# A change to a kernel

A Trainium2 kernel in raw Bass. Each change is traced through the code before it is run; then its result is given, and at the end why.

## The inputs

From the reference program:

~~~python
kernel_name = 'mk_cond_resid_d2_seqx_r2_710a6b'
~~~

The reference program's inputs, by name, type and shape:

~~~text
x: float32 [8, 512, 512]
cond_1024: float32 [8, 512]
mask_Bx1x1xS_ff0: float32 [8, 1, 1, 512]
L0_cond_c_attn_w: float32 [512, 1536]
L0_cond_c_attn_b: float32 [1536]
L0_cond_c_proj_w: float32 [512, 512]
L0_cond_c_proj_b: float32 [512]
L0_cond_uk_w: float32 [512, 512]
L0_cond_uk_b: float32 [512]
L0_cond_uv_w: float32 [512, 512]
L0_cond_uv_b: float32 [512]
L1_cond_Wx: float32 [512, 512]
L1_cond_Wh: float32 [512, 512]
L1_cond_b: float32 [512]
~~~

## The kernel

This version passes the check below. Parts that the changes do not touch are left out, as marked.

~~~python
from contextlib import ExitStack
import concourse.bass as bass
from concourse import mybir
P = 128
Q = 32
B = 8
S = 512
D = 512
H = 16
DH = D // H
C = D // P
HC = H // C
BLOCKS = S // P
PAIRS = B // 2
TRIPS = BLOCKS * PAIRS
UNITS = 2 * H
HEADS = TRIPS * UNITS
GROUPS = HEADS // HC
STEPS = S // (BLOCKS * PAIRS)
HALF = STEPS // 2
OUTS = S // HALF
SCALE = DH ** -0.5
ROOT = DH ** 0.5
BANK = 512
PROBS = 4
TURNED = 6
TILES = 2
VTILES = 3
TURN_LAG = 4
PV_LAG = 10
F32 = mybir.dt.float32
F32R = mybir.dt.float32r
ALU = mybir.AluOpType
ACT = mybir.ActivationFunctionType
AX = mybir.AxisListType
WEIGHT_LOADS = 16 * 2
SETUP_LOADS = 16 * 11
LAGS = {
    "DVE": {"xsplit": 0.7, "q": 0.7, "k": 0.7, "v": 0.2, "imgscore": 0.2, "score": 0.2, "turn": 0.2, "imgprob": 0.0,
            "total": 0.5, "norm": 0.2, "attnlow": 0.9, "proj": 0.2, "step": 0.1, "out": 0.2},
    "ACT": {"xsplit": 0.0, "q": 0.2, "k": 0.2, "score": 0.8, "turn": 0.2, "imgprob": 0.2, "imgturn": 0.2,
            "rowturn": 0.2, "norm": 0.6, "wx": 0.2, "x1n": 0.2, "step": 0.7},
    "POOL": {"mskload": 0.0, "keep": 0.2, "vstore": 1.0, "x1n": 0.8, "finished": 0.0, "out": 1.0},
    "SP": {"xload": 0.8, "vimgload": 0.9, "q": 1.3, "k": 1.3, "kqload": 1.4, "vload": 0.5},
}
DENSE_KINDS = ("q", "k", "v", "imgscore", "imgturn", "rowturn", "proj", "wx", "x1n", "out")
def block_of(g):
    return g // PAIRS
def main_order():
    out, seen, loads = [], set(), [("kqload", group, 0, 0.0) for group in range(TILES)]
    loads += [("vload", group, 0, 0.0) for group in range(VTILES)]
    def emit(events):
        for event in events:
            out.append(event)
            seen.add(event[:3])
            for load in list(loads):
                trip, k = divmod(load[1], 8)
                if (("k", trip, k % C) if load[0] == "kqload" else ("vstore", trip, k // C)) in seen:
                    out.append(load)
                    loads.remove(load)
    def chunk(g, c):
        return [("q", g, c, 1.5), ("k", g, c, 1.5), ("imgscore", g, c, 0.5)]
    def values(g, e):
        return [("v", g, 2 * e, 1.5), ("v", g, 2 * e + 1, 1.5), ("vstore", g, e, 0.0)]
    def begin(g):
        return [("xsplit", g, k, 0.0) for k in range(2)]
    def finish(g):
        last = "keep" if block_of(g) == BLOCKS - 1 else "wx"
        return ([("proj", g, c, 1.5) for c in range(C)] + [("xload", g + 2, 0, 0.0)] * (g + 2 < TRIPS)
                + [("x1n", g, e, 0.55) for e in range(2)]
                + [(last, g, c, 1.8 * (last == "wx")) for c in range(C)] + [("finished", g, 0, 0.0)])
    emit([("xload", 0, 0, 0.0), ("xload", 1, 0, 0.0), ("mskload", 0, 0, 0.0), ("mskload", 0, 1, 0.0),
          ("vimgload", 0, 0, 0.0), ("vimgload", 0, 1, 0.0)] + begin(0) + chunk(0, 0) + chunk(0, 1) + chunk(0, 2))
    side, until = [], 0
    for u in range(HEADS + 2 * H):
        g, h = divmod(u, UNITS)
        block, h2 = divmod(u, H)
        if h == 0 and g < TRIPS:
            side, until = values(g, 0) + chunk(g, 3) + values(g, 1), 9
        if h == 10:
            side, until = [], UNITS - 1
            if 0 < g <= TRIPS:
                side += finish(g - 1)
            if g + 1 < TRIPS:
                at = max(len(side) - 3, 0)
                side[at:at] = begin(g + 1)
                side += chunk(g + 1, 0) + chunk(g + 1, 1) + chunk(g + 1, 2)
        if h2 == 8 and 0 < block <= 2 * TRIPS:
            emit([("norm", block - 1, 0, 0.9)])
            if block + 1 < 2 * TRIPS:
                emit([("vimgload", (block + 1) // 2, (block + 1) % 2, 0.0)])
        if h2 == 9 and 0 < block <= 2 * TRIPS:
            emit([("attnlow", block - 1, 0, 0.0)])
        if u >= PV_LAG and (u - PV_LAG) % HC == 0 and u - PV_LAG < HEADS:
            v = (u - PV_LAG) // HC
            if v + VTILES < GROUPS:
                loads.append(("vload", v + VTILES, 0, 0.0))
            emit([("pv", v, 0, 0.1 + 0.213 * (block_of(v // 8) + 1))])
        if TURN_LAG <= u < HEADS + TURN_LAG:
            v = u - TURN_LAG
            emit([("turn", v, 0, 0.05 + 0.11 * (block_of(v // UNITS) + 1))])
        if u < HEADS:
            if u % HC == HC - 1 and u // HC + TILES < GROUPS:
                loads.append(("kqload", u // HC + TILES, 0, 0.0))
            emit([("score", u, 0, max(0.11, 0.053 * (block_of(g) + 1)) + 0.1)])
            if h2 == 15 and block + 2 < 2 * TRIPS:
                emit([("mskload", (block + 2) // 2, block % 2, 0.0)])
        if 0 < block <= 2 * TRIPS:
            emit({1: [("imgprob", block - 1, 0, 0.0)], 2: [("total", block - 1, 0, 0.0)],
                  4: [("imgturn", block - 1, 0, 0.15)], 5: [("rowturn", block - 1, 0, 0.5)]}.get(h2, []))
        take = len(side) if g >= TRIPS or h >= until else -(-len(side) // (until + 1 - h))
        emit(side[:take])
        side = side[take:]
    return out
def order():
    main = main_order()
    ends = {g: n for n, (kind, g, _, _) in enumerate(main) if kind == "finished"}
    begins = {}
    for n, (kind, g, _, _) in enumerate(main):
        if kind in ("wx", "keep"):
            begins.setdefault(g, n)
    place = {}
    for b in range(BLOCKS - 1):
        first, last = ends[(b + 1) * PAIRS - 1] + 1, begins[(b + 2) * PAIRS - 1]
        whole = sum(w for *_, w in main[first:last])
        done, n = 0.0, 0
        for at in range(first, last):
            done += main[at][3]
            while n < P and (done >= whole * (n + 0.5) / P
                             or at + 1 == begins.get((b + 1) * PAIRS + n // STEPS)):
                place.setdefault(at, []).append(b * P + n)
                n += 1
        assert n == P
    plan = {name: [] for name in ("PE", "DVE", "ACT", "POOL", "SP")}
    clock = 0.0
    def put(kind, g, i, w):
        nonlocal clock
        plan["PE"].append((len(plan["PE"]), kind, g, i))
        clock += w
        for name, lags in LAGS.items():
            if kind in lags:
                plan[name].append((clock + lags[kind], kind, g, i))
    def step(t):
        put("step", t, 0, 1.05)
        if t % HALF == 1 and t > HALF:
            put("out", t // HALF - 1, 0, 0.5)
    for at, (kind, g, i, w) in enumerate(main):
        put(kind, g, i, w)
        for t in place.get(at, []):
            step(t)
    put("tail", 0, 0, 4.0)
    for t in range((BLOCKS - 1) * P, S):
        step(t)
        clock += 1.2
    put("out", OUTS - 1, 0, 0.5)
    return {name: [event[1:] for event in sorted(plan[name], key=lambda event: event[0])] for name in plan}
def attention_recurrence(nc, x, cond, mask, w_qkv, b_qk, b_v, w_proj, b_proj, uk_w, uk_b, uv_w, uv_b,
                         w_x, w_h, b_h, ident_in, causal_in, headmask_in, out):
    ORDER = order()
    JOB = {}
    for kind, g, i in ORDER["PE"]:
        if kind in DENSE_KINDS:
            JOB[kind, g, i] = len(JOB)
    with ExitStack() as ctx:
        def sb(name, shape, dt=F32):
            return ctx.enter_context(nc.sbuf_tensor(name, shape, dt))
        def sem(name):
            return ctx.enter_context(nc.semaphore(name))
        wqkv_hi = sb("wqkv_hi", [P, C, 3 * D], F32R)
        wqkv_lo = sb("wqkv_lo", [P, C, 3 * D], F32R)
        wproj_hi = sb("wproj_hi", [P, C, D], F32R)
        wproj_lo = sb("wproj_lo", [P, C, D], F32R)
        wx = sb("wx", [P, C, D])
        wh = sb("wh", [P, C, D])
        bqk = sb("bqk", [P, 2, C])
        bv = sb("bv", [P, D])
        bproj = sb("bproj", [P, C])
        bx = sb("bx", [P, C])
# ... lines 179 to 181 left out
        xin = sb("xin", [P, 2, C, 2 * P])
        xT_hi = sb("xT_hi", [P, C, 2 * P], F32R)
        xT_lo = sb("xT_lo", [P, C, 2 * P], F32R)
        qs_hi = sb("qs_hi", [P, 2, 2 * P], F32R)
        qs_lo = sb("qs_lo", [P, 2, 2 * P], F32R)
# ... lines 187 to 209 left out
        pre = sb("pre", [P, C, Q])
        hist = sb("hist", [P, 2, C, B, HALF])
        x1out = sb("x1out", [P, D])
        imgT = sb("imgT", [P, C, B])
        dense = [ctx.enter_context(nc.psum_tensor(f"dense{i}", [P, BANK], F32)) for i in range(2)]
        scores = [ctx.enter_context(nc.psum_tensor(f"scores{i}", [P, BANK], F32)) for i in range(2)]
        turned = [ctx.enter_context(nc.psum_tensor(f"turned{i}", [P, BANK], F32)) for i in range(2)]
        pv = ctx.enter_context(nc.psum_tensor("pv", [P, BANK], F32))
        rec = ctx.enter_context(nc.psum_tensor("rec", [P, BANK], F32))
        vnew = vbuf[:, 0:2 * D].rearrange("p (e d) -> p e d", e=2)
        vtile = [vbuf[:, 2 * D + n * BLOCKS * P:2 * D + (n + 1) * BLOCKS * P].rearrange("p (n d) -> p n d", d=P)
                 for n in range(VTILES)]
        rinvx = x1nat[:, 0, :].rearrange("p (h q) -> p h q", h=H)
        rbc = x1nat[:, 1, :].rearrange("p (c q) -> p c q", c=C)
        spare = probsT[:].rearrange("p a n -> p (a n)")
        uk_raw = spare[:, 0:C * D].rearrange("p (o d) -> p o d", o=C)
        uv_raw = vbuf[:, 0:C * D].rearrange("p (o d) -> p o d", o=C)
        headmask = spare[:, C * D:(C + 1) * D]
        vimg_all = spare[:, (C + 1) * D:(C + 2) * D]
# ... lines 229 to 242 left out
        kq_dram = nc.dram_tensor("kq_dram", [3, PAIRS, P, C, 2, P + S], F32, kind="Internal").ap()
        v_dram = nc.dram_tensor("v_dram", [B, S, D], F32, kind="Internal").ap()
        vimg_dram = nc.dram_tensor("vimg_dram", [B, H, D], F32, kind="Internal").ap()
        x1_dram = nc.dram_tensor("x1_dram", [B, S, D], F32, kind="Internal").ap()
# ... lines 247 to 264 left out
        mask_ready = sem("mask_ready")
        q_high = sem("q_high")
        k_high = sem("k_high")
        q_stored = [sem(f"q_stored{i}") for i in range(2)]
        k_stored = [sem(f"k_stored{i}") for i in range(2)]
        tile_loaded = [sem(f"tile_loaded{i}") for i in range(TILES)]
        v_stored = [sem(f"v_stored{e}") for e in range(2)]
        v_loaded = [sem(f"v_loaded{i}") for i in range(VTILES)]
        dense_ready = sem("dense_ready")
        dense_copied = [sem(f"dense_copied{i}") for i in range(2)]
        scores_ready = sem("scores_ready")
        shifted_ready = sem("shifted_ready")
        probs_ready = sem("probs_ready")
        turned_ready = sem("turned_ready")
        turned_copied = [sem(f"turned_copied{i}") for i in range(2)]
        pv_done = sem("pv_done")
        dimg_ready = sem("dimg_ready")
        pimg_ready = sem("pimg_ready")
        total_ready = sem("total_ready")
# ... lines 284 to 294 left out
        x1out_loaded = sem("x1out_loaded")
        rec_ready = sem("rec_ready")
        rec_turned = sem("rec_turned")
        pre_ready = sem("pre_ready")
        h_ready = sem("h_ready")
        out_stored = sem("out_stored")
        def folded(ap):
            return ap.rearrange("p (j f c) -> p f j c", j=C, f=C)
        def bank(kind, g, i):
            return dense[JOB[kind, g, i] % 2]
        def copied(kind, g, i):
            return dense_copied[JOB[kind, g, i] % 2]
        def wait_bank(eng, kind, g, i):
            n = JOB[kind, g, i]
            if n > 1:
                eng.wait_ge(dense_copied[n % 2], n // 2)
        def wait_dense(eng, kind, g, i):
            eng.wait_ge(dense_ready, JOB[kind, g, i] + 1)
        def wait_copied(eng, kind, g, i):
            n = JOB[kind, g, i]
            eng.wait_ge(dense_copied[n % 2], n // 2 + 1)
        def heads_tile(group):
            n = P + P * (block_of(group // 8) + 1)
            return kq_tiles[:, group % TILES, 0:HC * n].rearrange("p (j n) -> p j n", j=HC)
        def rec_bank(t):
            return scores[0] if t >= (BLOCKS - 1) * P and t % 2 == 0 else rec
        def split_product(out, hi, lo, moving_hi, moving_lo, first, last):
            pe = nc.tensor
            pe.matmul(out, hi, moving_hi, start=first, stop=False)
            pe.matmul(out, hi, moving_lo, start=False, stop=False)
            return pe.matmul(out, lo, moving_hi, start=False, stop=last)
        def halves(e):
            return [(slice(None), slice(C // 2 * k, C // 2 * (k + 1)), slice(P * e, P * e + P)) for k in range(2)]
        block = ctx.enter_context(nc.Block())
        @block.sync
        def _(sp):
            for tile, a in ((ident[:], ident_in), (cond_sb, cond), (ukb[:], uk_b), (headmask, headmask_in),
                            (bv[:], uv_b.rearrange("(a n) -> a n", a=1).broadcast_to([P, D])),
                            (bqk[:], b_qk), (bproj[:], b_proj), (bx[:], b_h), (causal[:], causal_in),
                            (uk_raw, uk_w), (uv_raw, uv_w)):
                sp.dma_start(tile, a).then_inc(setup_loaded, 16)
            for i in range(2 * C):
                f, half = divmod(i, 2)
                sp.dma_start(raw_qkv[i], w_qkv[:, f, W2 * half:W2 * (half + 1)]).then_inc(qkv_loaded[i], 16)
            sp.wait_ge(setup_turned, 2 * C)
            for c in range(C):
                sp.dma_start(raw_proj[c], w_proj[:, c, :]).then_inc(proj_loaded, 16)
            for kind, g, i in ORDER["SP"]:
# ... lines 343 to 378 left out
                elif kind == "vload":
                    trip, k = divmod(g, 8)
                    p, r = divmod(trip, PAIRS)
                    e, c = divmod(k, C)
                    sp.wait_ge(v_stored[e], 16 * (trip + 1))
                    if g >= VTILES:
                        sp.wait_ge(pv_done, g - VTILES + 1)
# ... lines 386 to 389 left out
        def _(pool):
            pool.wait_ge(image_ready, 2)
            pool.dma_start(vimg_dram.rearrange("b h d -> (b h) d"), vimg_heads).then_inc(vimg_stored, 16)
            pool.dma_start(bv[:], b_v.rearrange("(a n) -> a n", a=1).broadcast_to([P, D])).then_inc(bv_loaded, 16)
            for tile, w in ((wx, w_x), (wh, w_h)):
                pool.dma_start(tile[:], w).then_inc(weights_loaded, 16)
            pool.wait_ge(setup_loaded, SETUP_LOADS)
            def load_x1(o):
                b, at = divmod(o * HALF, P)
                pool.wait_ge(x1_stored, 32 * PAIRS * (b + 1))
                if o:
                    pool.wait_ge(out_stored, 16 * o)
                pool.dma_start(x1out[:], x1_dram[:, P * b + at:P * b + at + HALF, :]).then_inc(x1out_loaded, 16)
            for kind, g, i in ORDER["POOL"]:
                p, r = divmod(g, PAIRS)
                if kind == "mskload":
                    if g == 0:
                        pool.wait_ge(low_ready, 2 * C)
                    else:
                        pool.wait_ge(shifted_ready, UNITS * (g - 1) + H * (i + 1))
                    pool.dma_start(msk[:, i, 0:P * (p + 1)], mask[2 * r + i, 0, 0:1, 0:P * (p + 1)]
                                   .broadcast_to([P, P * (p + 1)])).then_inc(msk_loaded[i], 16)
                    pool.wait_ge(msk_loaded[i], 16 * (g + 1))
                    pool.tensor_scalar(msk[:, i, 0:P * (p + 1)], msk[:, i, 0:P * (p + 1)], ROOT, None,
                                       ALU.mult).then_inc(mask_scaled, 1)
                    pool.wait_ge(mask_scaled, 2 * g + i + 1)
                    pool.tensor_tensor(msk[:, i, P * p:P * (p + 1)], msk[:, i, P * p:P * (p + 1)],
                                       causal[:], ALU.add).then_inc(mask_ready, 1)
                elif kind == "keep":
                    wait_copied(pool, "proj", g, C - 2)
                    wait_copied(pool, "proj", g, C - 1)
                    if i == 0:
                        pool.wait_ge(pre_ready, STEPS * (g - PAIRS + 1))
                    pool.tensor_copy(x1kept[:, :, r, :, i, :, :],
                                     x1T[:, i, :].rearrange("p (e a k t) -> p a k e t", e=2, a=PAIRS, k=2)
                                     ).then_inc(x1_kept, 1)
                elif kind == "vstore":
                    for n in range(2):
                        wait_copied(pool, "v", g, 2 * i + n)
                    pool.dma_start(v_dram[2 * r + i, P * p:P * p + P, :], vnew[:, i, :]).then_inc(v_stored[i], 16)
                elif kind == "x1n":
                    wait_copied(pool, "x1n", g, i)
                    pool.dma_start(x1_dram[2 * r + i, P * p:P * p + P, :], x1nat[:, i, :]).then_inc(x1_stored, 16)
                elif kind == "finished" and g == PAIRS - 1:
                    load_x1(0)
                elif kind == "out":
                    wait_copied(pool, "out", g, 0)
                    pool.dma_start(out[:, g * HALF:(g + 1) * HALF, :], x1out[:]).then_inc(out_stored, 16)
                    if g + 1 < OUTS:
                        load_x1(g + 1)
            pool.wait_ge(out_stored, 16 * OUTS)
            for e in range(2):
                pool.wait_ge(v_stored[e], 16 * TRIPS)
            pool.wait_ge(x1_stored, 32 * TRIPS)
            pool.wait_ge(vimg_stored, 16)
        @block.scalar
        def _(act):
            for i in range(2 * C):
                f, half = divmod(i, 2)
                act.wait_ge(qkv_loaded[i], 16)
                act.copy(wqkv_hi[:, f, W2 * half:W2 * (half + 1)], raw_qkv[i]).then_inc(high_ready, 1)
            act.wait_ge(setup_loaded, SETUP_LOADS)
            act.wait_ge(proj_loaded, 16 * C)
            for c in range(C):
                act.copy(wproj_hi[:, c, :], raw_proj[c]).then_inc(high_ready, 1)
            for kind, g, i in ORDER["ACT"]:
                p, r = divmod(g, PAIRS)
                if kind == "xsplit":
                    act.wait_ge(x_loaded[g % 2][i], 16 * (g // 2 + 1))
                    if g:
                        wait_dense(act, "v", g - 1, 3)
                    act.copy(xT_hi[:, 2 * i:2 * i + 2, :], xin[:, g % 2, 2 * i:2 * i + 2, :]).then_inc(xT_high, 1)
                elif kind in ("q", "k"):
                    wait_dense(act, kind, g, i)
                    n = 2 * g + i // 2
                    if kind == "q":
                        hi, t, stored, high = qs_hi, 0, q_stored, q_high
                        if g or i > 1:
                            wait_dense(act, "imgscore", *((g, i - 2) if i > 1 else (g - 1, i + 2)))
                    else:
                        hi, t, stored, high = ks_hi, 1, k_stored, k_high
                    if n:
                        act.wait_ge(stored[i % 2], 48 * n)
                    act.activation(hi[:, i % 2, :], bank(kind, g, i)[:, 0:2 * P], ACT.Identity,
                                   bias=bqk[:, t, i:i + 1]).then_inc(high, 1)
                elif kind == "score":
                    trip, u = divmod(g, UNITS)
                    n = P * (block_of(trip) + 1)
                    e, h = divmod(u, H)
                    act.wait_ge(shifted_ready, g + 1)
                    act.activation(probs[:, g % PROBS, 0:n], probs[:, g % PROBS, 0:n], ACT.Exp, scale=-1.0,
                                   bias=nmax[:, e, h:h + 1], accum_out=rowsum[:, e, h:h + 1]).then_inc(probs_ready, 1)
                elif kind == "turn" and g % 2:
                    n = P * (block_of(g // UNITS) + 1)
                    act.wait_ge(turned_ready, g + 1)
# ... lines 485 to 491 left out
                elif kind == "imgturn":
                    wait_dense(act, kind, g, 0)
                    if g:
                        act.wait_ge(attn_summed, g)
                    act.copy(pimgT[:], bank(kind, g, 0)[0:H, 0:P]).then_inc(copied(kind, g, 0), 1)
                elif kind == "rowturn":
                    wait_dense(act, kind, g, 0)
                    act.copy(x1nat[:, 1, :], bank(kind, g, 0)[:, :]).then_inc(copied(kind, g, 0), 1)
                elif kind == "norm":
                    for k, mine in enumerate(halves(g % 2)):
                        act.wait_ge(attn_ready, 2 * g + k + 1)
                        act.copy(attnT_hi[mine], x1T[mine]).then_inc(attn_high, 1)
                elif kind == "wx":
                    wait_dense(act, kind, g, i)
# ... lines 506 to 522 left out
        def _(dve):
            def split_qkv(i):
                f, half = divmod(i, 2)
                part = slice(W2 * half, W2 * (half + 1))
                dve.wait_ge(high_ready, i + 1)
                dve.tensor_tensor(wqkv_lo[:, f, part], raw_qkv[i], wqkv_hi[:, f, part].bitcast(F32), ALU.subtract
                                  ).then_inc(low_ready, 1)
            dve.memset(rec[:], 0.0).then_inc(zeroed, 1)
            dve.memset(kimg[:], 0.0).then_inc(zeroed, 1)
            dve.wait_ge(zeroed, 2)
            for e, banks in ((0, scores + turned), (1, dense + [pv, scores[1]])):
                for f in range(C):
                    dve.wait_ge(setup_turned, e * C + f + 1)
                    dve.tensor_copy(image_w[e][:, f, :], banks[f][:, :]).then_inc(setup_copied, 1)
            dve.wait_ge(setup_turned, 2 * C + 1)
            dve.tensor_copy(imgT[:], scores[0][:, 0:C * B].rearrange("p (f b) -> p f b", f=C)).then_inc(setup_copied, 1)
# ... lines 539 to 545 left out
            for j in range(HC):
                rows = slice(Q * j, Q * j + Q)
                dve.tensor_tensor(kimg[rows, :, :, j], scores[1][rows, 0:C * B].rearrange("p (c b) -> p c b", c=C),
                                  ukb[rows, :].unsqueeze(2).broadcast_to([Q, C, B]), ALU.add).then_inc(kimg_ready, 1)
            dve.wait_ge(kimg_ready, HC)
            dve.tensor_scalar(kimg[:], kimg[:], -SCALE, None, ALU.mult).then_inc(kimg_ready, 1)
# ... lines 552 to 558 left out
            dve.wait_ge(setup_product, 2)
            dve.tensor_tensor(vimg_all, turned[0][:, :], bv[:], ALU.add).then_inc(image_ready, 1)
            dve.wait_ge(image_ready, 1)
            dve.tensor_tensor(vimg_heads, vimg_all, headmask, ALU.mult).then_inc(image_ready, 1)
            for c in range(C):
                dve.wait_ge(high_ready, 2 * C + c + 1)
                dve.tensor_tensor(wproj_lo[:, c, :], raw_proj[c], wproj_hi[:, c, :].bitcast(F32), ALU.subtract
                                  ).then_inc(low_ready, 1)
            def set_out(r, half):
                dve.tensor_copy(x1step[:, half].rearrange("p f b t -> p f (b t)")
                                .rearrange("p f (g u) -> p g f u", g=PAIRS),
                                x1kept[:, r, :, half].rearrange("p g f e t -> p g f (e t)")
                                ).then_inc(x1_set_out, 1)
            for kind, g, i in ORDER["DVE"]:
                p, r = divmod(g, PAIRS)
                if kind == "xsplit":
                    half = slice(2 * i, 2 * i + 2)
                    dve.wait_ge(xT_high, 2 * g + i + 1)
                    dve.tensor_tensor(xT_lo[:, half, :], xin[:, g % 2, half, :], xT_hi[:, half, :].bitcast(F32), ALU.subtract
                                      ).then_inc(xT_low, 1)
                elif kind in ("q", "k"):
                    high, hi, lo, t = (q_high, qs_hi, qs_lo, 0) if kind == "q" else (k_high, ks_hi, ks_lo, 1)
                    dve.wait_ge(high, C * g + i + 1)
                    dve.scalar_tensor_tensor(out=lo[:, i % 2, :], in0=bank(kind, g, i)[:, 0:2 * P],
                                             scalar=bqk[:, t, i:i + 1], in1=hi[:, i % 2, :].bitcast(F32),
                                             op0=ALU.add, op1=ALU.subtract).then_inc(copied(kind, g, i), 1)
                elif kind == "v":
                    wait_dense(dve, kind, g, i)
                    e, half = divmod(i, 2)
                    if half == 0:
                        dve.wait_ge(bv_loaded, 16)
                        if g:
                            dve.wait_ge(v_stored[e], 16 * g)
                    cols = slice(half * D // 2, (half + 1) * D // 2)
                    dve.tensor_tensor(vnew[:, e, cols], bank(kind, g, i)[:, 0:D // 2], bv[:, cols], ALU.add
                                      ).then_inc(copied(kind, g, i), 1)
                elif kind == "imgscore":
                    wait_dense(dve, kind, g, i)
                    dve.tensor_reduce(nimg[:, g % 2, :, HC * i:HC * i + HC],
                                      bank(kind, g, i)[:, 0:4 * HC].rearrange("p (e k j) -> p e j k", e=2, k=2),
                                      AX.X, ALU.add).then_inc(copied(kind, g, i), 1)
                elif kind == "score":
                    trip, u = divmod(g, UNITS)
                    n = P * (block_of(trip) + 1)
                    e, h = divmod(u, H)
                    dve.wait_ge(scores_ready, g + 1)
                    if g >= PROBS:
# ... lines 606 to 610 left out
                    dve.tensor_tensor_reduce(out=probs[:, g % PROBS, 0:n], in0=scores[g % 2][:, 0:n],
                                             in1=msk[:, e, 0:n], scale=-SCALE, scalar=nimg[:, trip % 2, e, h:h + 1],
                                             op0=ALU.add, op1=ALU.min, accum_out=nmax[:, e, h:h + 1]
                                             ).then_inc(shifted_ready, 1)
                elif kind == "turn" and g % 2 == 0:
                    n = P * (block_of(g // UNITS) + 1)
                    dve.wait_ge(turned_ready, g + 1)
# ... lines 618 to 624 left out
                elif kind == "total":
                    e = g % 2
                    dve.wait_ge(pimg_ready, g + 1)
                    dve.wait_ge(probs_ready, H * (g + 1))
                    dve.tensor_tensor(total[:, e, :], rowsum[:, e, :], pimg[:, e, :], ALU.add).then_inc(total_ready, 1)
                    dve.wait_ge(total_ready, g + 1)
                    dve.reciprocal(rinv[:, e, :], total[:, e, :]).then_inc(recip_ready, 1)
# ... lines 632 to 637 left out
                elif kind == "norm":
                    dve.wait_ge(attn_summed, g + 1)
                    wait_copied(dve, "rowturn", g, 0)
                    if g > 1 and g % 2 == 0:
                        trip = g // 2 - 1
                        if block_of(trip) == BLOCKS - 1:
                            wait_dense(dve, "x1n", trip, 1)
                            dve.wait_ge(x1_kept, C * (trip - (BLOCKS - 1) * PAIRS + 1))
                        else:
# ... lines 647 to 661 left out
                elif kind == "step":
                    b, s = divmod(g, P)
                    r, s = divmod(s, STEPS)
                    if g == (BLOCKS - 1) * P:
                        dve.wait_ge(x1_kept, C * PAIRS)
                        for e in range(2):
                            dve.wait_ge(v_stored[e], 16 * TRIPS)
                    elif g % P == 0:
                        for c in (C - 2, C - 1):
# ... lines 671 to 676 left out
                    if b == BLOCKS - 1:
                        dve.tensor_tensor(pre[:, :, 0:B], pre[:, :, 0:B],
                                          bx[:].unsqueeze(2).broadcast_to([P, C, B]), ALU.add).then_inc(pre_ready, 1)
                        if s == 0:
                            set_out(r, 1)
                    else:
                        cells = xw[:, :, r, :, :, s] if b % 2 == 0 else xw[:, r, :, :, :, s]
                        sums = pre[:, :, 0:B].rearrange("p f (b e) -> p f b e", e=2)
                        dve.tensor_tensor(sums, sums, cells.rearrange("p a f e -> p f a e"), ALU.add).then_inc(pre_ready, 1)
                elif kind == "out":
                    wait_dense(dve, kind, g, 0)
                    dve.wait_ge(x1out_loaded, 16 * (g + 1))
                    dve.tensor_tensor(folded(x1out[:]),
                                      bank(kind, g, 0)[:, :].rearrange("p (f j c) -> p f j c", f=C, j=C),
                                      folded(x1out[:]), ALU.add).then_inc(copied(kind, g, 0), 1)
        @block.tensor
        def _(pe):
# ... lines 694 to 720 left out
            for kind, g, i in ORDER["PE"]:
                if kind in DENSE_KINDS:
                    wait_bank(pe, kind, g, i)
                    d = bank(kind, g, i)
                if kind in ("q", "k"):
                    if (kind, g, i) == ("q", 0, 0):
                        pe.wait_ge(low_ready, 2 * C)
                    w0 = D * (kind == "k") + P * i
                    for f in range(C):
                        if kind == "q" and i == 0 and f % 2 == 0:
                            pe.wait_ge(xT_low, 2 * g + f // 2 + 1)
                        last = split_product(d[:, 0:2 * P], wqkv_hi[:, f, w0:w0 + P], wqkv_lo[:, f, w0:w0 + P],
                                             xT_hi[:, f, :], xT_lo[:, f, :], f == 0, f == C - 1)
                    last.then_inc(dense_ready, 1)
                elif kind == "v":
                    e, half = divmod(i, 2)
                    w0 = 2 * D + half * D // 2
                    for f in range(C):
                        last = split_product(d[:, 0:D // 2], xT_hi[:, f, P * e:P * e + P], xT_lo[:, f, P * e:P * e + P],
                                             wqkv_hi[:, f, w0:w0 + D // 2], wqkv_lo[:, f, w0:w0 + D // 2],
                                             f == 0, f == C - 1)
                    last.then_inc(dense_ready, 1)
                elif kind == "imgscore":
                    wait_copied(pe, "q", g, i)
                    r = g % PAIRS
                    for e in range(2):
                        at, mine = 2 * HC * e, slice(P * e, P * e + P)
                        pe.matmul(d[:, at:at + 2 * HC], qs_hi[:, i % 2, mine], kimgx[:, i, 2 * r + e, :],
                                  start=True, stop=False)
                        last = pe.matmul(d[:, at:at + HC], qs_lo[:, i % 2, mine], kimgx[:, i, 2 * r + e, 0:HC],
                                         start=False, stop=True)
                    last.then_inc(dense_ready, 1)
                elif kind == "score":
                    trip, u = divmod(g, UNITS)
                    n = P * (block_of(trip) + 1)
                    group, j = divmod(g, HC)
                    if j == 0:
                        pe.wait_ge(tile_loaded[group % TILES], 48 * (group // TILES + 1))
# ... lines 759 to 785 left out
                elif kind == "imgturn":
                    pe.wait_ge(pimg_ready, g + 1)
                    pe.transpose(d[0:H, 0:P], pimg[:, g % 2, :], ident[:]).then_inc(dense_ready, 1)
                elif kind == "rowturn":
                    pe.wait_ge(rinv_ready, g + 1)
                    for c in range(C):
                        last = pe.transpose(d[:, P * c:P * c + P],
                                            rinvx[:, HC * c:HC * c + HC, :].rearrange("p j q -> p (j q)"), ident[:])
                    last.then_inc(dense_ready, 1)
                elif kind == "norm":
                    wait_copied(pe, "imgturn", g, 0)
# ... lines 797 to 801 left out
                elif kind == "proj":
# ... lines 803 to 806 left out
                    for c in range(C):
                        last = split_product(d[:, 0:2 * P], wproj_hi[:, c, P * i:P * i + P],
                                             wproj_lo[:, c, P * i:P * i + P], attnT_hi[:, c, :],
                                             attnT_lo[:, c, :], c == 0, c == C - 1)
                    last.then_inc(dense_ready, 1)
                elif kind == "wx":
                    if i == 0:
                        pe.wait_ge(weights_loaded, WEIGHT_LOADS)
                    for f in range(C):
                        last = pe.matmul(d[:, 0:2 * P], wx[:, f, P * i:P * i + P], x1T[:, f, :],
                                         start=f == 0, stop=f == C - 1)
                    last.then_inc(dense_ready, 1)
                elif kind == "x1n":
                    if i == 0:
                        wait_copied(pe, "proj", g, C - 2)
                        wait_copied(pe, "proj", g, C - 1)
                    for f in range(C):
                        last = pe.transpose(d[:, P * f:P * f + P], x1T[:, f, P * i:P * i + P], ident[:])
                    last.then_inc(dense_ready, 1)
                elif kind == "step":
                    before = (g - 1) % STEPS
                    d = rec_bank(g)
                    tail = g >= (BLOCKS - 1) * P
                    if tail:
                        half = g // HALF % 2
                        if g % HALF == 0:
                            pe.wait_ge(x1_set_out, g // HALF - (BLOCKS - 1) * P // HALF + 1)
                        pe.wait_ge(rec_turned, g - 1)
                        for f in range(C):
                            for j in range(C):
                                pe.matmul(d[Q * j:Q * j + B, 0:P], x1step[:, half, f, :, g % HALF],
                                          wx[:, f, :].rearrange("p (a j c) -> p a j c", a=C, j=C)[:, :, j, :],
                                          start=f == 0, stop=False)
                    elif g == 0:
                        pe.wait_ge(weights_loaded, WEIGHT_LOADS)
                    pe.wait_ge(h_ready, g + 1)
                    for f in range(C):
                        for j in range(C):
                            last = pe.matmul(d[Q * j:Q * j + B, 0:P], hist[:, before // HALF, f, :, before % HALF],
                                             wh[:, f, P * j:P * j + P], start=f == 0 and not tail, stop=f == C - 1)
                    last.then_inc(rec_ready, 1)
                elif kind == "out":
                    pe.wait_ge(h_ready, (g + 1) * HALF + 1)
                    for f in range(C):
                        last = pe.transpose(d[:, P * f:P * f + P],
                                            hist[:, g % 2, f, :, :].rearrange("p b s -> p (b s)"), ident[:])
                    last.then_inc(dense_ready, 1)
def kernel(x, cond_1024, mask_Bx1x1xS_ff0, L0_cond_c_attn_w, L0_cond_c_attn_b, L0_cond_c_proj_w,
           L0_cond_c_proj_b, L0_cond_uk_w, L0_cond_uk_b, L0_cond_uv_w, L0_cond_uv_b, L1_cond_Wx,
# ... lines 856 to 866 left out
    def folded(a, axis):
        axis %= a.ndim
        cut = a.reshape(a.shape[:axis] + (C, C, Q) + a.shape[axis + 1:])
        return np.swapaxes(cut, axis, axis + 1).reshape(a.shape)
    def chunked(a):
        return np.swapaxes(a.reshape((C, P) + a.shape[1:]), 0, 1)
# ... lines 873 to 888 left out
    aps = {name: nc.dram_tensor(name, a.shape, mybir.dt.from_np(a.dtype), kind="ExternalInput").ap()
           for name, a in arrays.items()}
    out = nc.dram_tensor("out", (B, S, D), F32, kind="ExternalOutput").ap()
# ... lines 892 to 894 left out
~~~

## The check

Each version is built for the chip and then run in the instruction-level simulator with its race detector on. The run must end, and the outputs must be finite and agree with the reference within bounds. A version can fail by a data race, a semaphore race, a deadlock, NaN or inf, wrong values, a read of memory that it has not written, or a refusal by the build. The simulator fills memory that was never written with NaN and refuses most reads of bytes that still belong to an earlier tile.

## Change 1, to the kernel above

~~~diff
--- before.py
+++ after.py
@@ -40,7 +40,7 @@
             "total": 0.5, "norm": 0.2, "attnlow": 0.9, "proj": 0.2, "step": 0.1, "out": 0.2},
     "ACT": {"xsplit": 0.0, "q": 0.2, "k": 0.2, "score": 0.8, "turn": 0.2, "imgprob": 0.2, "imgturn": 0.2,
             "rowturn": 0.2, "norm": 0.6, "wx": 0.2, "x1n": 0.2, "step": 0.7},
-    "POOL": {"mskload": 0.0, "keep": 0.2, "vstore": 1.0, "x1n": 0.8, "finished": 0.0, "out": 1.0},
+    "POOL": {"mskload": 0.9, "mskscale": 1.0, "keep": 0.2, "vstore": 1.0, "x1n": 0.8, "finished": 0.0, "out": 1.0},
     "SP": {"xload": 0.8, "vimgload": 0.9, "q": 1.3, "k": 1.3, "kqload": 1.4, "vload": 0.5},
 }
 DENSE_KINDS = ("q", "k", "v", "imgscore", "imgturn", "rowturn", "proj", "wx", "x1n", "out")
@@ -61,7 +61,7 @@
     def chunk(g, c):
         return [("q", g, c, 1.5), ("k", g, c, 1.5), ("imgscore", g, c, 0.5)]
     def values(g, e):
-        return [("v", g, 2 * e, 1.5), ("v", g, 2 * e + 1, 1.5), ("vstore", g, e, 0.0)]
+        return [("v", g, e, 2.7), ("vstore", g, e, 0.0)]
     def begin(g):
         return [("xsplit", g, k, 0.0) for k in range(2)]
     def finish(g):
@@ -69,7 +69,7 @@
         return ([("proj", g, c, 1.5) for c in range(C)] + [("xload", g + 2, 0, 0.0)] * (g + 2 < TRIPS)
                 + [("x1n", g, e, 0.55) for e in range(2)]
                 + [(last, g, c, 1.8 * (last == "wx")) for c in range(C)] + [("finished", g, 0, 0.0)])
-    emit([("xload", 0, 0, 0.0), ("xload", 1, 0, 0.0), ("mskload", 0, 0, 0.0), ("mskload", 0, 1, 0.0),
+    emit([("xload", 0, 0, 0.0), ("xload", 1, 0, 0.0), ("mskload", 0, 0, 0.0), ("mskload", 0, 1, 0.0), ("mskscale", 0, 0, 0.0), ("mskscale", 0, 1, 0.0),
           ("vimgload", 0, 0, 0.0), ("vimgload", 0, 1, 0.0)] + begin(0) + chunk(0, 0) + chunk(0, 1) + chunk(0, 2))
     side, until = [], 0
     for u in range(HEADS + 2 * H):
@@ -91,6 +91,8 @@
                 emit([("vimgload", (block + 1) // 2, (block + 1) % 2, 0.0)])
         if h2 == 9 and 0 < block <= 2 * TRIPS:
             emit([("attnlow", block - 1, 0, 0.0)])
+            if block + 1 < 2 * TRIPS:
+                emit([("mskscale", (block + 1) // 2, (block + 1) % 2, 0.0)])
         if u >= PV_LAG and (u - PV_LAG) % HC == 0 and u - PV_LAG < HEADS:
             v = (u - PV_LAG) // HC
             if v + VTILES < GROUPS:
@@ -157,10 +159,16 @@
 def attention_recurrence(nc, x, cond, mask, w_qkv, b_qk, b_v, w_proj, b_proj, uk_w, uk_b, uv_w, uv_b,
                          w_x, w_h, b_h, ident_in, causal_in, headmask_in, out):
     ORDER = order()
-    JOB = {}
+    JOB, DONE, uses, turn = {}, {}, [0, 0, 0], 0
     for kind, g, i in ORDER["PE"]:
         if kind in DENSE_KINDS:
-            JOB[kind, g, i] = len(JOB)
+            n = turn % (2 if ("step", 0, 0) in JOB else 3)
+            JOB[kind, g, i] = n, uses[n]
+            uses[n] += 1
+            turn += 1
+            DONE[kind, g, i] = turn
+        elif (kind, g) == ("step", 0):
+            JOB[kind, g, i] = 2, uses[2]
     with ExitStack() as ctx:
         def sb(name, shape, dt=F32):
             return ctx.enter_context(nc.sbuf_tensor(name, shape, dt))
@@ -216,6 +224,7 @@
         turned = [ctx.enter_context(nc.psum_tensor(f"turned{i}", [P, BANK], F32)) for i in range(2)]
         pv = ctx.enter_context(nc.psum_tensor("pv", [P, BANK], F32))
         rec = ctx.enter_context(nc.psum_tensor("rec", [P, BANK], F32))
+        banks = dense + [rec]
         vnew = vbuf[:, 0:2 * D].rearrange("p (e d) -> p e d", e=2)
         vtile = [vbuf[:, 2 * D + n * BLOCKS * P:2 * D + (n + 1) * BLOCKS * P].rearrange("p (n d) -> p n d", d=P)
                  for n in range(VTILES)]
@@ -271,7 +280,7 @@
         v_stored = [sem(f"v_stored{e}") for e in range(2)]
         v_loaded = [sem(f"v_loaded{i}") for i in range(VTILES)]
         dense_ready = sem("dense_ready")
-        dense_copied = [sem(f"dense_copied{i}") for i in range(2)]
+        dense_copied = [sem(f"dense_copied{i}") for i in range(3)]
         scores_ready = sem("scores_ready")
         shifted_ready = sem("shifted_ready")
         probs_ready = sem("probs_ready")
@@ -301,18 +310,18 @@
         def folded(ap):
             return ap.rearrange("p (j f c) -> p f j c", j=C, f=C)
         def bank(kind, g, i):
-            return dense[JOB[kind, g, i] % 2]
+            return banks[JOB[kind, g, i][0]]
         def copied(kind, g, i):
-            return dense_copied[JOB[kind, g, i] % 2]
+            return dense_copied[JOB[kind, g, i][0]]
         def wait_bank(eng, kind, g, i):
-            n = JOB[kind, g, i]
-            if n > 1:
-                eng.wait_ge(dense_copied[n % 2], n // 2)
+            n, before = JOB[kind, g, i]
+            if before:
+                eng.wait_ge(dense_copied[n], before)
         def wait_dense(eng, kind, g, i):
-            eng.wait_ge(dense_ready, JOB[kind, g, i] + 1)
+            eng.wait_ge(dense_ready, DONE[kind, g, i])
         def wait_copied(eng, kind, g, i):
-            n = JOB[kind, g, i]
-            eng.wait_ge(dense_copied[n % 2], n // 2 + 1)
+            n, before = JOB[kind, g, i]
+            eng.wait_ge(dense_copied[n], before + 1)
         def heads_tile(group):
             n = P + P * (block_of(group // 8) + 1)
             return kq_tiles[:, group % TILES, 0:HC * n].rearrange("p (j n) -> p j n", j=HC)
@@ -409,6 +418,7 @@
                         pool.wait_ge(shifted_ready, UNITS * (g - 1) + H * (i + 1))
                     pool.dma_start(msk[:, i, 0:P * (p + 1)], mask[2 * r + i, 0, 0:1, 0:P * (p + 1)]
                                    .broadcast_to([P, P * (p + 1)])).then_inc(msk_loaded[i], 16)
+                elif kind == "mskscale":
                     pool.wait_ge(msk_loaded[i], 16 * (g + 1))
                     pool.tensor_scalar(msk[:, i, 0:P * (p + 1)], msk[:, i, 0:P * (p + 1)], ROOT, None,
                                        ALU.mult).then_inc(mask_scaled, 1)
@@ -424,8 +434,7 @@
                                      x1T[:, i, :].rearrange("p (e a k t) -> p a k e t", e=2, a=PAIRS, k=2)
                                      ).then_inc(x1_kept, 1)
                 elif kind == "vstore":
-                    for n in range(2):
-                        wait_copied(pool, "v", g, 2 * i + n)
+                    wait_copied(pool, "v", g, i)
                     pool.dma_start(v_dram[2 * r + i, P * p:P * p + P, :], vnew[:, i, :]).then_inc(v_stored[i], 16)
                 elif kind == "x1n":
                     wait_copied(pool, "x1n", g, i)
@@ -457,7 +466,7 @@
                 if kind == "xsplit":
                     act.wait_ge(x_loaded[g % 2][i], 16 * (g // 2 + 1))
                     if g:
-                        wait_dense(act, "v", g - 1, 3)
+                        wait_dense(act, "v", g - 1, 1)
                     act.copy(xT_hi[:, 2 * i:2 * i + 2, :], xin[:, g % 2, 2 * i:2 * i + 2, :]).then_inc(xT_high, 1)
                 elif kind in ("q", "k"):
                     wait_dense(act, kind, g, i)
@@ -584,13 +593,11 @@
                                              op0=ALU.add, op1=ALU.subtract).then_inc(copied(kind, g, i), 1)
                 elif kind == "v":
                     wait_dense(dve, kind, g, i)
-                    e, half = divmod(i, 2)
-                    if half == 0:
+                    if g == 0:
                         dve.wait_ge(bv_loaded, 16)
-                        if g:
-                            dve.wait_ge(v_stored[e], 16 * g)
-                    cols = slice(half * D // 2, (half + 1) * D // 2)
-                    dve.tensor_tensor(vnew[:, e, cols], bank(kind, g, i)[:, 0:D // 2], bv[:, cols], ALU.add
+                    else:
+                        dve.wait_ge(v_stored[i], 16 * g)
+                    dve.tensor_tensor(vnew[:, i, :], bank(kind, g, i)[:, :], bv[:], ALU.add
                                       ).then_inc(copied(kind, g, i), 1)
                 elif kind == "imgscore":
                     wait_dense(dve, kind, g, i)
@@ -733,11 +740,10 @@
                                              xT_hi[:, f, :], xT_lo[:, f, :], f == 0, f == C - 1)
                     last.then_inc(dense_ready, 1)
                 elif kind == "v":
-                    e, half = divmod(i, 2)
-                    w0 = 2 * D + half * D // 2
+                    mine = slice(P * i, P * i + P)
                     for f in range(C):
-                        last = split_product(d[:, 0:D // 2], xT_hi[:, f, P * e:P * e + P], xT_lo[:, f, P * e:P * e + P],
-                                             wqkv_hi[:, f, w0:w0 + D // 2], wqkv_lo[:, f, w0:w0 + D // 2],
+                        last = split_product(d[:, :], xT_hi[:, f, mine], xT_lo[:, f, mine],
+                                             wqkv_hi[:, f, 2 * D:3 * D], wqkv_lo[:, f, 2 * D:3 * D],
                                              f == 0, f == C - 1)
                     last.then_inc(dense_ready, 1)
                 elif kind == "imgscore":
@@ -839,6 +845,7 @@
                                           start=f == 0, stop=False)
                     elif g == 0:
                         pe.wait_ge(weights_loaded, WEIGHT_LOADS)
+                        wait_bank(pe, "step", 0, 0)
                     pe.wait_ge(h_ready, g + 1)
                     for f in range(C):
                         for j in range(C):
~~~

### Trace

1. The diff, in order.
 - `LAGS["POOL"]`: `mskload` goes to 0.9, and a new kind `mskscale` has 1.0.
 - `values`: one `v` per e (weight 2.7), then `vstore`.
 - `emit`: scales for (0,0) and (0,1) at the start, later ones at `h2 == 9`.
 - `JOB`/`DONE`: (bank, earlier uses), modulo 3 until step 0, then modulo 2. `("step",0,0)` holds `2, uses[2]`.
 - `banks = dense + [rec]`, three `dense_copied` semaphores, and rewritten helpers.
 - Pool: mask scaling split off, and `vstore` waits once. ACT: `xsplit` waits for `v` 1.
 - DVE and PE: `v` is 512 columns wide. PE step 0 gains `wait_bank`.

2. Bank arithmetic. Jobs 0, 1, 2, 3 take banks 0, 1, 2, 0 with counts 0, 0, 0, 1. Job 3 waits `dense_copied[0] >= 1`. `DONE` is 1, 2, 3, 4, matching the single `dense_ready` stream of PE. After step 0, `turn % 2` picks only banks 0 and 1. Whatever the alternation, `uses[n]` counts that bank's earlier jobs, so the modulus change cannot misnumber a wait.

3. Can increments from ACT and DVE on one `dense_copied[n]` be confused? PE starts a job on bank n only after every earlier user's increment, and the next increment needs `dense_ready` of that job. Increments on one semaphore therefore form a chain. For q and k, DVE increments after waiting `q_high`/`k_high`, so ACT's read is also finished. This closes, bank collision included.

4. First use of `rec`. It is job 2, `("imgscore",0,0)`. `dve.memset(rec[:], 0.0)` is followed by `dve.wait_ge(zeroed, 2)` before DVE's setup copies and splits, and PE waits `low_ready >= 2 * C` at q 0. The memset is complete before. PE lines 694 to 720 are left out, but they are earlier on PE.

5. Last dense use of `rec`. Step 0 runs `wait_bank(pe, "step", 0, 0)`, which is `dense_copied[2] >= uses[2]`: all users drained. Can that consumer sit behind DVE step 0 in its own queue? The largest dense lag on DVE is 0.7. Step 0 adds 1.05 and then 0.1, so its key is at least 1.15 past the job. On ACT, dense lags are 0.2 against 1.05 + 0.7. The consumer comes first, so no cycle arises.

6. Does the loss of zeros in `rec` matter? Steps write rows `Q*j : Q*j+B`, 8 of each 32. The other 24 rows now hold finite dense results. The printed uses take `pre[:, :, 0:B]`. The transposing line is left out, but the tail already uses `scores[0]` this way with old score rows in it. Matmuls for the four j values are in different quadrants, and the Trainium skill's PSUM page makes the start flag clear a bank per quadrant, so the four groups stay independent.

7. Code waiting on only proj `C - 2` and `C - 1` formerly covered both semaphores. Is a third job left uncovered?
 - PE `x1n` needs proj 0 to 3. Issuing job m implies all jobs up to m−3 are copied. proj 1 is at most m−3, and 2 and 3 are waited for explicitly. Covered.
 - Pool `keep` occurs only for trips 12 to 15, in modulo 2.
 - DVE step 0 reads `xw` filled by `wx` of trip 3. In trip 4 the side list has 23 entries from h=10: two each at h=10 and 11, then one. wx0 lands at h=15, wx1 at 16, wx2 at 19. At h=20 imgturn precedes wx3, and rowturn is at 21, then `finished`. Numbering wx0 as n: wx1 n+1, wx2 n+2, imgturn n+3, wx3 n+4, rowturn n+5.
 - imgturn reused wx0's bank, so PE waited for its copy; wx3 did the same for wx1. Step 0 lies after `finished` on PE. The DVE waits cover wx2 and wx3, and its dependence on PE's step covers wx0 and wx1. The step's own wait lines (671 to 676) are partly left out, but it cannot read the PE result without one.

8. `v`. Output `[128,512]` fp32 is 2048 bytes, exactly one bank, and the moving width is 512, the limit on the Trainium skill's tensor page. All twelve matmuls target one region, with start only at f=0 and stop at the end. Weights `2*D:3*D` are columns 1024 to 1535 of 1536. Each e has one DVE write of `vnew[:, i, :]`, covering both former halves.

9. `v` buffers. At g=0 both adds follow `bv_loaded >= 16`, because i=0 waits as well as i=1. At g=5 each waits `v_stored[i] >= 80`, five stores of 16. At g=15 it is 240. Pool's single `wait_copied` names the only write. PE's overwrite partner `xT_hi` is released by `wait_dense("v", g-1, 1)`. The order is v0, chunk 3, v1, so v1 is the last reader of xT. `DONE` of v1 exceeds those of q, k in chunk 3. `xT_lo` follows `xT_high`.

10. Mask. Load for block b+2 is emitted at `h2 == 15` of block b, and scale at `h2 == 9` of block b+1, naming the same (trip, half).
 - Block 0 loads (1,0); block 1 scales (1,0).
 - Block 29 loads (15,1); block 30 scales (15,1). Block 31 emits neither.
 - `mask_scaled` thresholds run 1, 2, 3 to 32 in the emission order, and `mask_ready` follows.

 At the start, keys are 0.9 for both loads and 1.0 for both scales, so loads precede. The DMA is awaited through `msk_loaded[i]` before the multiply, and the add waits on `mask_scaled`.

11. Could Pool's new order deadlock? The load waits for shifted heads of block b, emitted before it, and DVE's key is +0.2 against +0.9. The scale precedes the first score of b+2 by seven heads. `keep` entries fall at h=15 to 20, away from scale points 9 and 25, and depend on steps already placed. The side list of 7 entries from h=0 ends at h=6, before the next one at 10. SP's `vload` (+0.5) waits for `vstore`; DVE's add needs only the previous trip's store. No cycle shows.

12. Weighing. A third bank removes one job of back-pressure. The printed buffers have their own waits: `qs_hi` on imgscore, `ks_hi` on stores, `pimgT` on `attn_summed`, `vnew` on stores. ACT's `x1n` lines and the `rinvx` writes are left out, a small remainder of risk. The riskiest access is step 0's write into `rec` after dense use, closed by `wait_bank(pe, "step", 0, 0)`. The `xw` read is next, closed by the imgturn and wx3 bank reuse. The forecast is a pass.

Verdict before the run: it passes the check (chance of passing: 86 in 100).

### Result

The version passed the check. It also gave the right result on a Trainium2 chip.

## Why change 1 passed

A near version deadlocked:

~~~text
DeadlockException: Deadlock detected!
simulate(): machine quiescent with 50 timeline(s) still parked — deadlock:
  core 0 I-119: parked on SemWait { wait: SyncWait { sync_type: semaphore, id: 139, ant_name: Some("v_stored0"), wait_mode: sem_ge_imm, wait_value: Some(16), wait_reg: None }, receive_overhead_ns: 0 }
  core 0 I-12453: parked on SemWait { wait: SyncWait { sync_type: semaphore, id: 149, ant_name: Some("shifted_ready"), wait_mode: sem_ge_imm, wait_value: Some(1), wait_reg: None }, receive_overhead_ns: 29 }
~~~

From that version to this one:

~~~diff
--- before.py
+++ after.py
@@ -41,5 +41,5 @@
     "ACT": {"xsplit": 0.0, "q": 0.2, "k": 0.2, "score": 0.8, "turn": 0.2, "imgprob": 0.2, "imgturn": 0.2,
             "rowturn": 0.2, "norm": 0.6, "wx": 0.2, "x1n": 0.2, "step": 0.7},
-    "POOL": {"mskload": 0.9, "mskscale": 0.0, "keep": 0.2, "vstore": 1.0, "x1n": 0.8, "finished": 0.0, "out": 1.0},
+    "POOL": {"mskload": 0.9, "mskscale": 1.0, "keep": 0.2, "vstore": 1.0, "x1n": 0.8, "finished": 0.0, "out": 1.0},
     "SP": {"xload": 0.8, "vimgload": 0.9, "q": 1.3, "k": 1.3, "kqload": 1.4, "vload": 0.5},
 }
~~~

The most easily broken place is the order on the Pool queue after the split. `mskscale` begins with `pool.wait_ge(msk_loaded[i], 16 * (g + 1))`, and only the `mskload` branch, on the same queue, issues the DMA that raises that semaphore.

`order()` sorts every engine's list except PE's by clock plus lag. The four initial mask events have weight 0.0, so they all sit at clock 0. Here the keys are 0.9 for both loads and 1.0 for both scales, so both DMAs are issued first. Later pairs have nine heads between load and scale, each adding at least 0.21 to the clock.

The near version had `"mskscale": 0.0`. Its initial scales sorted before their loads, so Pool waited for `msk_loaded[0] >= 16` with the load behind it. Pool never reached `vstore`, which fits the wait on `v_stored0` for 16, likely SP's first `vload`. No first shifted score appeared, which fits the wait on `shifted_ready` for 1. DVE's mask wait is probably in left-out lines. The message does not name the Pool wait. The deciding rule comes from the code: a queue must issue a load before it waits for it.

The third bank holds because `wait_bank(pe, "step", 0, 0)` drains `rec` before step 0.

The trace in hindsight. The forecast was right. Step 10 decided it: "loads precede", with keys 0.9 and 1.0.

Step 7 is false in "two each at h=10 and 11": 23 entries over 22 heads give two at h=10 and one at h=11. Hence wx0 to wx3 fall at h=16, 17, 20 and 21, with imgturn before wx2 and rowturn before wx3. "imgturn reused wx0's bank" is false: wx2 reuses wx0's and rowturn reuses wx1's. Step 12 repeats this as "the imgturn and wx3 bank reuse". Step 11 is false in "h=15 to 20": keeps fall within h=16 to 21, and the last trip's at h=10.

Steps 6, 7 and 12 touched left-out lines; the pass and correct chip result support their closures.

To carry over. When a load and the wait for it become separate events on one sorted queue, compute both sort keys for the initial zero-weight events as well as for the steady state, and check that the load sorts first.
